# A change to a kernel

A Trainium2 kernel in raw Bass. Each change is traced through the code before it is run; then its result is given, and at the end why.

## The inputs

From the reference program:

~~~python
kernel_name = 'mk_dlrm_tower_d1_rec_r8_0800b3'
~~~

The reference program's inputs, by name, type and shape:

~~~text
r_dense_t: float32 [512, 256]
ids: int32 [512, 26]
tbl_0: float32 [1250, 64]
tbl_1: float32 [12500, 64]
tbl_2: float32 [12500, 64]
tbl_3: float32 [1250, 64]
tbl_4: float32 [1000, 64]
tbl_5: float32 [1000, 64]
tbl_6: float32 [12500, 64]
tbl_7: float32 [1250, 64]
tbl_8: float32 [1250, 64]
tbl_9: float32 [1250, 64]
tbl_10: float32 [1000, 64]
tbl_11: float32 [12500, 64]
tbl_12: float32 [1000, 64]
tbl_13: float32 [1000, 64]
tbl_14: float32 [1000, 64]
tbl_15: float32 [125000, 64]
tbl_16: float32 [1250, 64]
tbl_17: float32 [125000, 64]
tbl_18: float32 [1250, 64]
tbl_19: float32 [125000, 64]
tbl_20: float32 [12500, 64]
tbl_21: float32 [12500, 64]
tbl_22: float32 [1000, 64]
tbl_23: float32 [1000, 64]
tbl_24: float32 [12500, 64]
tbl_25: float32 [1000, 64]
W_top1: float32 [768, 512]
b_top1: float32 [512]
W_top2: float32 [512, 256]
b_top2: float32 [256]
W_top3: float32 [256, 1]
L0_rec_Wd: float32 [128, 256]
L0_rec_gd: float32 [128]
L0_rec_bd: float32 [128]
L0_rec_Ws: float32 [128, 64]
L0_rec_gs: float32 [128]
L0_rec_bs: float32 [128]
L0_rec_Wsi: float32 [32, 26]
L0_rec_gsi: float32 [32]
L0_rec_bsi: float32 [32]
L0_rec_Wl: float32 [512, 528]
L0_rec_gl: float32 [512]
L0_rec_bl: float32 [512]
~~~

## The kernel

This version passes the check below. Parts that the changes do not touch are left out, as marked.

~~~python
import numpy as np
import concourse.bass as bass
from concourse import mybir
from contextlib import ExitStack
BATCH = 512
N_SP = 26
D_SP = 64
E = 128
PROJ = 32
D_DENSE = 256
MAXD = 512
DIMS = 384
H1, H2 = 512, 256
EPS = 1e-5
P = 128
TILES = BATCH // P
HALF = P // 2
GROUPS = HALF * N_SP // P
CHUNKS = 4
EX = HALF // CHUNKS
SLOTS = 2 * EX // 4
COLS = EX * PROJ
LAST_OF = [((EX * (m + 1)) * N_SP - 1) // P for m in range(CHUNKS)]
PAIRS = [list(range(0 if m == 0 else LAST_OF[m - 1] + 1, LAST_OF[m] + 1)) for m in range(CHUNKS)]
NEEDS = [list(range(EX * m * N_SP // P, LAST_OF[m] + 1)) for m in range(CHUNKS)]
FIRST_EX = [P * g // N_SP for g in range(GROUPS)]
SPAN = max((P * g + P - 1) // N_SP - FIRST_EX[g] + 1 for g in range(GROUPS))
PAIR_CHUNKS = PROJ // 2 * PROJ // P
EXTRA = 2 + 2 * PROJ
GRAM = 2 + PROJ
DUP = PROJ // 2
ZB = 2 + (GRAM + DUP) * PROJ
def feature_pairs():
    k = 1 + np.arange(PAIR_CHUNKS)[:, None, None] * 4 + np.arange(4)[None, :, None]
    first = np.broadcast_to(np.arange(PROJ)[None, None, :], (PAIR_CHUNKS, 4, PROJ))
    return first.reshape(PAIR_CHUNKS, P), ((first + k) % PROJ).reshape(PAIR_CHUNKS, P), \
        np.broadcast_to(k, first.shape).reshape(PAIR_CHUNKS, P)
def example_order():
    order = np.zeros(P, np.int64)
    for b in range(P):
        half, m, i = b // HALF, b % HALF // EX, b % EX
        order[32 * (i % 4) + SLOTS * m + (EX // 4) * half + i // 4] = b
    return order
def dlrm_tower(nc, table, ids, setup_a, setup_b, w_pairs, w_dense_token, w_top1, w_top1_dense, w_top2, dense, w_dense, out):
    F32, BF16, I32 = mybir.dt.float32, mybir.dt.bfloat16, mybir.dt.int32
    ALU, ACT, AX = mybir.AluOpType, mybir.ActivationFunctionType, mybir.AxisListType
    HT = H1 // P
    ctx = ExitStack()
    with ctx:
        def sb(name, shape, dt=F32):
            return ctx.enter_context(nc.sbuf_tensor(name, shape, dt))
        def bank(name, cols=512):
            return ctx.enter_context(nc.psum_tensor(name, [P, cols], F32))
        def sem(name):
            return ctx.enter_context(nc.semaphore(name))
# ... lines 56 to 58 left out
        A = sb("setup_a_sb", [P, setup_a.shape[1]])
        B = sb("setup_b_sb", [P, setup_b.shape[1]])
        a_at, b_at = [0], [0]
        def part(of, at, n):
            at[0] += n
            return of[:, at[0] - n:at[0]]
# ... lines 65 to 77 left out
        gl = part(B, b_at, 3)
        bl = part(B, b_at, 3)
        b1 = part(B, b_at, HT)
# ... lines 81 to 86 left out
        ones = sb("ones", [P, P])
# ... lines 88 to 101 left out
        wx = sb("wx", [PROJ, MAXD])
        wf = sb("wf", [EXTRA, MAXD])
        m_sel = sb("m_sel", [P, PAIR_CHUNKS, EXTRA])
        m_tmp = sb("m_tmp", [P, PAIR_CHUNKS, EXTRA])
        m_x = sb("m_x", [PROJ, EXTRA])
        w1 = sb("w1", [P, 3, H1])
        w1_d = sb("w1_d", [P, 2, H1])
        w2 = sb("w2", [P, HT, H2])
        bias1 = sb("bias1", [P, HT])
        dn = sb("dn", [P, 2, BATCH])
        wd = sb("wd", [P, 2, E])
        xt = sb("xt", [P, BATCH])
        x_sq = sb("x_sq", [P, BATCH])
        x_std = sb("x_std", [P, BATCH])
        x_sum = sb("x_sum", [P, TILES])
        h1_dense = sb("h1_dense", [P, HT, BATCH])
        rows_t = sb("rows_t", [P, 4, P])
        prod = sb("prod", [P, 4, 2, D_SP])
        q_var = sb("q_var", [P, 4, 2])
# ... lines 121 to 145 left out
        p_g = bank("p_g")
        p_a = bank("p_a")
        p_b = bank("p_b")
        def sems(*names):
            return [ctx.enter_context(nc.semaphore(name)) for name in names]
        ids_in, a_in, b_in, wp_in, w1_in, w1_d_in, w2_in, dn_in = sems(
            "ids_in", "a_in", "b_in", "wp_in", "w1_in", "w1_d_in", "w2_in", "dn_in")
        ones_made, tok_ones_made, dve_step, idx_made = sems("ones_made", "tok_ones_made", "dve_step", "idx_made")
        ws_centred, col_sums, ws_ws, x_proj, x_var, x_squared, x_rooted, extra_done, sums_done, bias_done = sems(
            "ws_centred", "col_sums", "ws_ws", "x_proj", "x_var", "x_squared", "x_rooted", "extra_done", "sums_done",
            "bias_done")
        wsi_ready, wsc_ready, quad_ready, wd_ready, proj_ready, shift_ready, select_ready, x_ready = sems(
            "wsi_ready", "wsc_ready", "quad_ready", "wd_ready", "proj_ready", "shift_ready", "select_ready", "x_ready")
        dense_done, dense_out, pair_means, extra_mean, pairs_ready, wf_ready, bias_ready, top_ready = sems(
            "dense_done", "dense_out", "pair_means", "extra_mean", "pairs_ready", "wf_ready", "bias_ready", "top_ready")
        sums_out, = sems("sums_out")
        gathered = sems(*[f"gathered{m}" for m in range(CHUNKS)])
        rt_done, rt_out, q_done, prod_done, q_red, q_rooted, q_inverted, rows_scaled, mix_done, mix_out = sems(
            "rt_done", "rt_out", "q_done", "prod_done", "q_red", "q_rooted", "q_inverted", "rows_scaled",
            "mix_done", "mix_out")
        y_done, y_squared, y_red, y_rooted, y_inverted, tok_made, x_put, gram_done, gram_out = sems(
            "y_done", "y_squared", "y_red", "y_rooted", "y_inverted", "tok_made", "x_put", "gram_done", "gram_out")
        z_turned, zb_made, zt_done, zt_out, zc_done, zc_out, z_squared, z_summed, zvar_done, z_rooted = sems(
            "z_turned", "zb_made", "zt_done", "zt_out", "zc_done", "zc_out", "z_squared", "z_summed", "zvar_done",
            "z_rooted")
        z_inverted, h1_done, h1_scaled, h1_summed, h1_out, h2_done, h2_out, out_done, out_put, stored = sems(
            "z_inverted", "h1_done", "h1_scaled", "h1_summed", "h1_out", "h2_done", "h2_out", "out_done", "out_put",
            "stored")
        block = ctx.enter_context(nc.Block())
        def back(t, m, k):
            return (t, m - k) if k <= m else (t - 1, m - k + CHUNKS)
        def real(t, m=0):
            return not isinstance(t, int) or 0 <= t < TILES
        def n(t, m=0):
            return CHUNKS * t + m + 1
        def free_after(eng, sem, count):
            if not isinstance(count, int) or count > 0:
                eng.wait_ge(sem, count)
        def chunk_cols(g, m):
            lo = max(FIRST_EX[g], EX * m)
            hi = min((P * g + P - 1) // N_SP, EX * m + EX - 1) + 1
            return (lo - EX * m) * PROJ, (hi - EX * m) * PROJ, lo - FIRST_EX[g], hi - FIRST_EX[g]
        @block.sync
        def _(sp):
            sp.dma_start(ids_sb[:, :, :], ids).then_inc(ids_in, 16)
            sp.dma_start(A[:, :], setup_a).then_inc(a_in, 16)
            sp.dma_start(wd[:, :, :], w_dense).then_inc(dn_in, 16)
            sp.dma_start(dn[:, :, :], dense).then_inc(dn_in, 16)
            sp.dma_start(w1_d[:, :, :], w_top1_dense).then_inc(w1_d_in, 16)
            sp.dma_start(B[:, :], setup_b).then_inc(b_in, 16)
            sp.dma_start(wp[:, :, :], w_pairs).then_inc(wp_in, 16)
            sp.dma_start(wx[:, :], w_dense_token).then_inc(wp_in, 16)
            sp.wait_ge(gathered[0], 32 * len(PAIRS[0]))
            for k in range(3):
                sp.dma_start(w1[:, k, :], w_top1[:, k, :]).then_inc(w1_in, 16)
            for k in range(HT // 2):
                sp.dma_start(w2[:, 2 * k:2 * k + 2, :], w_top2[:, 2 * k:2 * k + 2, :]).then_inc(w2_in, 16)
            sp.wait_ge(out_put, TILES)
            sp.dma_start(out, y_sb[:, :]).then_inc(stored, 16)
            sp.wait_ge(stored, 16)
        @block.gpsimd
        def _(pool):
            pool.wait_ge(ids_in, 16)
            pool.tensor_tensor(idx[:, :, :], ids_sb[:, 0:TILES, :],
                               ids_sb[:, TILES:TILES + 1, :].broadcast_to([P, TILES, 2 * GROUPS]), ALU.add)\
                .then_inc(idx_made, 1)
            pool.wait_ge(idx_made, 1)
            for t in range(TILES):
                for m in range(CHUNKS):
                    if t:
                        pool.wait_ge(mix_done, n(t - 1, min(m + 1, CHUNKS - 1)))
                    for g in PAIRS[m]:
                        for half in range(2):
                            c = half * GROUPS + g
                            pool.indirect_dma_start(
                                out=rows[:, g, half, :], out_offset=None, in_=table,
                                in_offset=bass.IndirectOffsetOnAxis(ap=idx[:, t, c:c + 1], axis=0))\
                                .then_inc(gathered[m], 16)
        @block.tensor
        def _(pe):
            pe.wait_ge(ones_made, 1)
            pe.wait_ge(a_in, 16)
            pe.matmul(p_rt[:, 0:P], centre, ws2, start=True, stop=True)
            pe.matmul(p_rt[:, P:2 * P], ws2, centre, start=True, stop=True).then_inc(ws_centred, 1)
            pe.wait_ge(wsi_ready, 1)
            pe.matmul(p_q[0:9, 0:PROJ], ones[0:N_SP, 0:9], wsi_c[:, :], start=True, stop=True).then_inc(col_sums, 1)
            pe.wait_ge(wsc_ready, 1)
            pe.matmul(p_mix[:, 0:P], wsc[:, :], wsc[:, :], start=True, stop=True).then_inc(ws_ws, 1)
            pe.wait_ge(wd_ready, 1)
            pe.wait_ge(dn_in, 32)
            for k in range(2):
                mm = pe.matmul(p_a[:, :], wd[:, k, :], dn[:, k, :], start=(k == 0), stop=(k == 1))
            mm.then_inc(x_proj, 1)
            pe.wait_ge(x_squared, 1)
            pe.matmul(p_b[:, :], ones[:, :], x_sq[:, :], start=True, stop=True).then_inc(x_var, 1)
            def dense_share(h):
                at = {0: p_y[:, 0:BATCH], 1: p_y[:, BATCH:2 * BATCH], 2: p_g[:, :], 3: p_b[:, :]}[h]
                pe.wait_ge(w1_d_in, 16)
                if h == 3:
                    pe.wait_ge(x_rooted, 1)
                for k in range(2):
                    mm = pe.matmul(at, w1_d[:, k, h * P:(h + 1) * P], dn[:, k, :], start=(k == 0), stop=(k == 1))
                mm.then_inc(dense_done, 1)
            def extra_weights(chunks):
                pe.wait_ge(select_ready, 1)
                pe.wait_ge(dense_out, HT)
                for c in chunks:
                    pe.matmul(p_b[0:EXTRA, :], m_sel[:, c, :], wp[:, c, :], start=(c == 0), stop=False)
                if PAIR_CHUNKS - 1 in chunks:
                    pe.matmul(p_b[0:EXTRA, :], m_x[:, :], wx[:, :], start=False, stop=True).then_inc(extra_done, 1)
            def token_sums():
                pe.wait_ge(x_ready, TILES)
                for t in range(TILES):
                    mm = pe.matmul(p_a[:, t:t + 1], xt[:, t * P:(t + 1) * P], ones[:, 0:1], start=True, stop=True)
                mm.then_inc(sums_done, 1)
            def top_bias():
                pe.wait_ge(wf_ready, 1)
                pe.wait_ge(w1_in, 48)
                for h in range(HT):
                    for k in range(3):
                        mm = pe.matmul(p_b[:, h:h + 1], w1[:, k, h * P:(h + 1) * P], bl[:, k:k + 1],
                                       start=(k == 0), stop=(k == 2))
                mm.then_inc(bias_done, 1)
            def transpose_rows(t, m):
                pe.wait_ge(gathered[m], 32 * len(PAIRS[m]) * (t + 1))
                for i, g in enumerate(PAIRS[m]):
                    mm = pe.transpose(p_rt[:, i * P:(i + 1) * P],
                                      rows[:, g, :, :].rearrange("p h d -> p (h d)"), ident)
                mm.then_inc(rt_done, 1)
            def quad_rows(t, m):
                pe.wait_ge(rt_out, n(t, m))
                for i in range(len(PAIRS[m])):
                    mm = pe.matmul(p_q[:, i * P:(i + 1) * P], rows_t[:, i, :], quad[:, :], start=True, stop=True)
                mm.then_inc(q_done, 1)
            def mix_tables(t, m):
                pe.wait_ge(rows_scaled, n(t, m))
                for i, g in enumerate(NEEDS[m]):
                    lo, hi, j0, j1 = chunk_cols(g, m)
                    mm = pe.matmul(p_mix[:, lo:hi], rows[:, g, :, :].rearrange("p h d -> p (h d)"),
                                   proj[:, g, j0:j1, :], start=(i == 0), stop=(i == len(NEEDS[m]) - 1),
                                   skip_group_check=True)
                mm.then_inc(mix_done, 1)
            def widen(t, m):
                pe.wait_ge(mix_out, n(t, m))
                for half in range(2):
                    free_after(pe, tok_made, 2 * n(t, m) - 3 + half)
                    o = p_y[:, half * COLS:(half + 1) * COLS]
                    r = slice(half * D_SP, (half + 1) * D_SP)
                    pe.matmul(o, ws_g[r, :], mix[r, :], start=True, stop=False)
                    pe.matmul(o, shift_l[:, :], shift_r[:, :, :], start=False, stop=True).then_inc(y_done, 1)
            def token_products(t, m):
                pe.wait_ge(tok_made, 2 * n(t, m))
                pe.wait_ge(x_put, n(t, m))
                free_after(pe, gram_out, n(t, m) - 1)
                for b in range(2 * EX):
                    j, s = b % 4, (EX // 4) * (b // EX) + b % EX // 4
                    mm = pe.matmul(p_g[32 * j:32 * j + 32, s * GRAM:(s + 1) * GRAM], tok[:, m % 2, b, 2:GRAM],
                                   tok[:, m % 2, b, :], start=True, stop=True)
                mm.then_inc(gram_done, 1)
            def turn_features(t):
                pe.wait_ge(zb_made, t + 1)
                free_after(pe, out_put, t)
                pe.transpose(p_b[0:EXTRA, 0:P], zb[:, 0:EXTRA], ident)
                for c in range(PAIR_CHUNKS):
                    mm = pe.transpose(p_a[:, c * P:(c + 1) * P], zp[:, c * P:(c + 1) * P], ident)
                mm.then_inc(zt_done, 1)
            def interact(t):
                pe.wait_ge(zt_out, t + 1)
                for o in range(4):
                    for c in range(PAIR_CHUNKS):
                        pe.matmul(p_a[:, o * P:(o + 1) * P], wp[:, c, o * P:(o + 1) * P], zt[:, c, :],
                                  start=(c == 0), stop=False)
                    mm = pe.matmul(p_a[:, o * P:(o + 1) * P], wf[:, o * P:(o + 1) * P],
                                   zt[0:EXTRA, PAIR_CHUNKS, :], start=False, stop=True)
                mm.then_inc(zc_done, 1)
            def feature_variance(t):
                pe.wait_ge(z_summed, t + 1)
                pe.matmul(p_b[:, 0:P], ones[:, :], z_sum[:, :], start=True, stop=True).then_inc(zvar_done, 1)
            def top1(t):
                pe.wait_ge(zc_out, t + 1)
                for h in range(HT):
                    for k in range(3):
                        mm = pe.matmul(p_a[:, h * P:(h + 1) * P], w1[:, k, h * P:(h + 1) * P], zc[:, k, :],
                                       start=(k == 0), stop=(k == 2))
                mm.then_inc(h1_done, 1)
            def top2(t):
                pe.wait_ge(h1_out, t + 1)
                for o in range(H2 // P):
                    for k in range(HT):
                        mm = pe.matmul(p_b[:, o * P:(o + 1) * P], w2[:, k, o * P:(o + 1) * P], h1[:, k, :],
                                       start=(k == 0), stop=(k == HT - 1))
                mm.then_inc(h2_done, 1)
            def top3(t):
                pe.wait_ge(h2_out, t + 1)
                for k in range(H2 // P):
                    mm = pe.matmul(p_a[0:1, 0:P], w3[:, k:k + 1], h2[:, k, :], start=(k == 0), stop=(k == 1))
                mm.then_inc(out_done, 1)
            def step(t, m):
                before, third = back(t, m, 1), back(t, m, 3)
                if real(t):
                    transpose_rows(t, m)
                if m == 0 and isinstance(t, int) and t == 0:
                    dense_share(1)
                if m == 1 and real(t - 2):
                    feature_variance(t - 2)
                if real(*before):
                    mix_tables(*before)
                if m == 0 and real(t - 2):
                    interact(t - 2)
                if m == 2 and real(t - 2):
                    top2(t - 2)
                if real(t):
                    quad_rows(t, m)
                if m == 3 and real(t - 1):
                    turn_features(t - 1)
                if real(*third):
                    token_products(*third)
                if m == 1 and real(t - 2):
                    top1(t - 2)
                if m == 2 and real(t - 2):
                    top3(t - 2)
                if real(*before):
                    widen(*before)
            dense_share(0)
            pe.wait_ge(quad_ready, 1)
            pe.wait_ge(proj_ready, 1)
            step(0, 0)
            dense_share(2)
            dense_share(3)
            pe.wait_ge(dense_out, 2)
            pe.wait_ge(shift_ready, 1)
            step(0, 1)
            pe.wait_ge(proj_ready, 2)
            step(0, 2)
            extra_weights([0, 1])
            step(0, 3)
            extra_weights([2, 3])
            step(1, 0)
            token_sums()
            step(1, 1)
            top_bias()
            step(1, 2)
            pe.wait_ge(sums_out, 1)
            pe.wait_ge(bias_ready, 1)
            step(1, 3)
            pe.wait_ge(pairs_ready, PAIR_CHUNKS)
            pe.wait_ge(top_ready, 1)
            pe.wait_ge(w2_in, 32)
            with pe.Fori(2, TILES) as t:
                for m in range(CHUNKS):
                    step(t, m)
            for t in range(TILES, TILES + 2):
                for m in range(3 if t > TILES else CHUNKS):
                    step(t, m)
        @block.scalar
        def _(act):
            act.wait_ge(a_in, 16)
            act.activation(q_std[:, 0, 0:1], eps, ACT.Sqrt)
            act.wait_ge(x_proj, 1)
            act.activation(x_sq[:, :], p_a[:, :], ACT.Square, scale=float(E) ** -0.5).then_inc(x_squared, 1)
            act.wait_ge(x_var, 1)
            act.activation(x_std[:, :], p_b[:, :], ACT.Sqrt, bias=eps).then_inc(x_rooted, 1)
            def rows_out(t, m):
                act.wait_ge(rt_done, n(t, m))
                w = len(PAIRS[m]) * P
                act.activation(rows_t[:, 0:len(PAIRS[m]), :], p_rt[:, 0:w], ACT.Copy).then_inc(rt_out, 1)
            def mix_move(t, m):
                act.wait_ge(mix_done, n(t, m))
                act.activation(mix[:, :], p_mix[:, :], ACT.Copy).then_inc(mix_out, 1)
            def row_root(t, m):
                act.wait_ge(q_red, n(t, m))
                k = len(PAIRS[m])
                act.activation(q_std[:, 0:k, :], q_var[:, 0:k, :], ACT.Sqrt, bias=eps).then_inc(q_rooted, 1)
            def gram_move(t, m):
                if m == 0:
                    free_after(act, zb_made, t)
                act.wait_ge(gram_done, n(t, m))
                act.activation(grams[:, :, m * SLOTS:(m + 1) * SLOTS].rearrange("p c s -> p s c"),
                               p_g[:, 0:SLOTS * GRAM].rearrange("p (s c) -> p s c", c=GRAM),
                               ACT.Copy).then_inc(gram_out, 1)
            def put_dense_token(t, m):
                if isinstance(t, int):
                    act.wait_ge(x_ready, t + 1)
                src = xt[:, bass.ds(t * P, P)].rearrange("p (j s) -> p s j", j=4)[:, m * SLOTS:(m + 1) * SLOTS, :]
                act.activation(tok[:, m % 2, :, 0].rearrange("p (s j) -> p s j", j=4), src, ACT.Copy)\
                    .then_inc(x_put, 1)
            def square(t, m):
                for half in range(2):
                    act.wait_ge(y_done, 2 * n(t, m) - 1 + half)
                    act.activation(sq[:, half * COLS:(half + 1) * COLS], p_y[:, half * COLS:(half + 1) * COLS],
                                   ACT.Square, scale=float(PROJ) ** -0.5).then_inc(y_squared, 1)
            def token_root(t, m):
                act.wait_ge(y_red, 2 * n(t, m))
                act.activation(y_std[:, :], y_var[:, :], ACT.Sqrt, bias=eps).then_inc(y_rooted, 1)
            def dense_move(h):
                act.wait_ge(dense_done, h + 1)
                at = {0: p_y[:, 0:BATCH], 1: p_y[:, BATCH:2 * BATCH], 2: p_g[:, :], 3: p_b[:, :]}[h]
                act.activation(h1_dense[:, h, :], at, ACT.Copy).then_inc(dense_out, 1)
            def centre_extra():
                act.wait_ge(extra_mean, 1)
                act.activation(wf[:, :], p_b[0:EXTRA, :], ACT.Identity, bias=less_mean_x).then_inc(wf_ready, 1)
            def scale_pairs(c):
                act.wait_ge(pair_means, 1)
                act.wait_ge(extra_done, 1)
                act.activation(wp[:, c, :], wp[:, c, :], ACT.Identity, bias=less_mean[:, c:c + 1],
                               scale=aa[:, c:c + 1]).then_inc(pairs_ready, 1)
            def finish_top():
                act.wait_ge(bias_ready, 1)
                for h in range(HT):
                    act.activation(h1_dense[:, h, :], h1_dense[:, h, :], ACT.Identity, bias=bias1[:, h:h + 1])
                for k in range(3):
                    i = act.activation(w1[:, k, :], w1[:, k, :], ACT.Copy, scale=gl[:, k:k + 1])
                i.then_inc(top_ready, 1)
            def features_out(t):
                act.wait_ge(zt_done, t + 1)
                act.activation(zt[:, 0:PAIR_CHUNKS, :], p_a[:, :], ACT.Copy)
                act.activation(zt[0:EXTRA, PAIR_CHUNKS, :], p_b[0:EXTRA, 0:P], ACT.Copy).then_inc(zt_out, 1)
            def interactions_out(t):
                act.wait_ge(zc_done, t + 1)
                act.activation(zc[:, :, :], p_a[:, :], ACT.Copy).then_inc(zc_out, 1)
                act.wait_ge(zc_out, t + 1)
                act.activation(z_sq[:, :, :], zc[:, :, :], ACT.Square, scale=float(MAXD) ** -0.5).then_inc(z_squared, 1)
            def feature_root(t):
                act.wait_ge(zvar_done, t + 1)
                act.activation(z_std[:, :], p_b[:, 0:P], ACT.Sqrt, bias=eps).then_inc(z_rooted, 1)
            def relu1(t):
                act.wait_ge(h1_summed, t + 1)
                act.activation(h1[:, :, :], h1_pre[:, :, :], ACT.Relu).then_inc(h1_out, 1)
            def relu2(t):
                act.wait_ge(h2_done, t + 1)
                for o in range(H2 // P):
                    i = act.activation(h2[:, o, :], p_b[:, o * P:(o + 1) * P], ACT.Relu, bias=b2[:, o:o + 1])
                i.then_inc(h2_out, 1)
            def outputs(t):
                act.wait_ge(out_done, t + 1)
                act.activation(y_sb[:, bass.ds(t * P, P)], p_a[0:1, 0:P], ACT.Copy).then_inc(out_put, 1)
            def step(t, m):
                before, second, third = (back(t, m, k) for k in (1, 2, 3))
                if real(t):
                    rows_out(t, m)
                if m == 1 and real(t - 2):
                    feature_root(t - 2)
                if real(*second):
                    token_root(*second)
                if real(*before):
                    mix_move(*before)
                if m == 0 and real(t - 2):
                    interactions_out(t - 2)
                if m == 2 and real(t - 2):
                    relu2(t - 2)
                if m == 3 and real(t - 1):
                    features_out(t - 1)
                if real(t):
                    row_root(t, m)
                if real(*third):
                    gram_move(*third)
                if m == 2 and real(t - 2):
                    outputs(t - 2)
                if real(*before):
                    put_dense_token(*before)
                    square(*before)
                if m == 1 and real(t - 2):
                    relu1(t - 2)
            dense_move(0)
            step(0, 0)
            for h in range(1, HT):
                dense_move(h)
            for m in range(1, CHUNKS):
                step(0, m)
            step(1, 0)
            centre_extra()
            scale_pairs(0)
            scale_pairs(1)
            step(1, 1)
            scale_pairs(2)
            scale_pairs(3)
            step(1, 2)
            step(1, 3)
            finish_top()
            with act.Fori(2, TILES) as t:
                for m in range(CHUNKS):
                    step(t, m)
            for t in range(TILES, TILES + 2):
                for m in range(3 if t > TILES else CHUNKS):
                    step(t, m)
        @block.vector
        def _(dve):
            steps = [0]
            def done(i):
                steps[0] += 1
                i.then_inc(dve_step, 1)
                dve.wait_ge(dve_step, steps[0])
            dve.memset(ones[:, :], 1.0).then_inc(ones_made, 1)
            dve.memset(tok[:, :, :, 1], 1.0)
            done(dve.memset(zb[:, 1:2], 1.0))
# ... lines 541 to 543 left out
            done(dve.tensor_scalar(mean_t, mean_t, 1.0 / PROJ, None, ALU.mult))
            dve.tensor_scalar(wsi_c[:, :], wsi_t, mean_t, None, ALU.subtract).then_inc(wsi_ready, 1)
            dve.wait_ge(ws_centred, 1)
            dve.tensor_copy(wsc[:, :], p_rt[:, 0:P]).then_inc(wsc_ready, 1)
# ... lines 548 to 558 left out
            def make_proj(g0, g1):
                wide = [P, g1 - g0, SPAN, PROJ]
                dve.tensor_tensor(proj[:, g0:g1, :, :], wsi_rows[:, g0:g1, :].unsqueeze(2).broadcast_to(wide),
                                  own[:, g0:g1, :].unsqueeze(3).broadcast_to(wide), ALU.mult).then_inc(proj_ready, 1)
# ... lines 563 to 580 left out
            dve.tensor_copy(shift_r[:, :, :], split[:, 0, E:E + PROJ].unsqueeze(1).broadcast_to([9, EX, PROJ]))\
                .then_inc(shift_ready, 1)
            def dense_token(t):
                at = slice(t * P, (t + 1) * P)
                dve.wait_ge(x_rooted, 1)
                done(dve.reciprocal(xt[:, at], x_std[:, at]))
                done(dve.tensor_tensor(xt[:, at], xt[:, at], p_a[:, at], ALU.mult))
                dve.tensor_scalar(xt[:, at], xt[:, at], gd, bd, ALU.mult, ALU.add).then_inc(x_ready, 1)
            def selectors():
                dve.wait_ge(b_in, 16)
                dve.tensor_tensor(ac, gb[:, 0, :], gb[:, 3, :], ALU.mult)
                dve.tensor_tensor(ca, gb[:, 1, :], gb[:, 2, :], ALU.mult)
                dve.tensor_tensor(cc, gb[:, 2, :], gb[:, 3, :], ALU.mult)
                done(dve.tensor_tensor(aa, gb[:, 0, :], gb[:, 1, :], ALU.mult))
                wide = [P, PAIR_CHUNKS, EXTRA]
                done(dve.tensor_tensor(m_sel[:, :, :], hot[:, 0, :, :], ac.unsqueeze(2).broadcast_to(wide), ALU.mult))
                for w, s in ((1, ca), (2, cc)):
                    done(dve.tensor_tensor(m_tmp[:, :, :], hot[:, w, :, :], s.unsqueeze(2).broadcast_to(wide), ALU.mult))
                    done(dve.tensor_tensor(m_sel[:, :, :], m_sel[:, :, :], m_tmp[:, :, :], ALU.add))
                done(dve.tensor_scalar(m_x[:, :], hot_x[:, 0, :], gb_x[:, 0:1], None, ALU.mult))
                dve.wait_ge(wp_in, 32)
                dve.scalar_tensor_tensor(out=m_x[:, :], in0=hot_x[:, 1, :], scalar=gb_x[:, 1:2], in1=m_x[:, :],
                                         op0=ALU.mult, op1=ALU.add).then_inc(select_ready, 1)
            def pair_sums(chunks):
                for c in chunks:
                    i = dve.tensor_reduce(row_sum[:, c:c + 1], wp[:, c, :], AX.X, ALU.add)
                if PAIR_CHUNKS - 1 in chunks:
                    done(i)
                    dve.scalar_tensor_tensor(out=less_mean, in0=row_sum, scalar=-1.0 / MAXD, in1=aa, op0=ALU.mult,
                                             op1=ALU.mult).then_inc(pair_means, 1)
            def extra_sums():
                dve.wait_ge(extra_done, 1)
                done(dve.tensor_reduce(row_sum_x, p_b[0:EXTRA, :], AX.X, ALU.add))
                dve.tensor_scalar(less_mean_x, row_sum_x, -1.0 / MAXD, None, ALU.mult).then_inc(extra_mean, 1)
            def scale_rows(t, m):
                k, g0 = len(PAIRS[m]), PAIRS[m][0]
                here = rows[:, g0:g0 + k, :, :]
                dve.wait_ge(q_done, n(t, m))
                dve.tensor_tensor(prod[:, 0:k, :, :], p_q[:, 0:k * P].rearrange("p (g h d) -> p g h d", h=2, d=D_SP),
                                  here, ALU.mult).then_inc(prod_done, 1)
                dve.wait_ge(prod_done, n(t, m))
                dve.tensor_reduce(q_var[:, 0:k, :], prod[:, 0:k, :, :], AX.X, ALU.add).then_inc(q_red, 1)
                dve.wait_ge(q_rooted, n(t, m))
                dve.reciprocal(q_inv[:, 0:k, :], q_std[:, 0:k, :]).then_inc(q_inverted, 1)
                dve.wait_ge(q_inverted, n(t, m))
                dve.tensor_tensor(here, here, q_inv[:, 0:k, :].unsqueeze(3).broadcast_to([P, k, 2, D_SP]),
                                  ALU.mult).then_inc(rows_scaled, 1)
            def token_variance(t, m):
                for half in range(2):
                    dve.wait_ge(y_squared, 2 * n(t, m) - 1 + half)
                    dve.tensor_reduce(y_var[:, half * EX:(half + 1) * EX],
                                      sq[:, half * COLS:(half + 1) * COLS].rearrange("p (b q) -> p b q", q=PROJ),
                                      AX.X, ALU.add).then_inc(y_red, 1)
            def make_tokens(t, m):
                dve.wait_ge(y_rooted, n(t, m))
                dve.reciprocal(y_inv[:, :], y_std[:, :]).then_inc(y_inverted, 1)
                dve.wait_ge(y_inverted, n(t, m))
                free_after(dve, gram_done, n(t, m) - 2)
                for half in range(2):
                    b = slice(half * EX, (half + 1) * EX)
                    dve.tensor_tensor(tok[:, m % 2, b, 2:GRAM],
                                      p_y[:, half * COLS:(half + 1) * COLS].rearrange("p (b q) -> p b q", q=PROJ),
                                      y_inv[:, b].unsqueeze(2).broadcast_to([P, EX, PROJ]), ALU.mult)\
                        .then_inc(tok_made, 1)
            def features(t):
                dve.wait_ge(gram_out, n(t, CHUNKS - 1))
                free_after(dve, zt_done, t)
                dve.transpose(zb[:, 2:2 + GRAM * PROJ], grams[:, :, :].rearrange("p c s -> p (c s)"))\
                    .then_inc(z_turned, 1)
                dve.wait_ge(z_turned, 2 * t + 1)
                dve.tensor_copy(zb[:, 0:1], x_sum[:, bass.ds(t, 1)])
                at = 2 + GRAM * PROJ
                dve.tensor_copy(zb[:, at:at + DUP * PROJ], zb[:, 2 + 2 * PROJ:2 + (2 + DUP) * PROJ])\
                    .then_inc(z_turned, 1)
                dve.wait_ge(z_turned, 2 * t + 2)
                base = zb[:, EXTRA + PROJ:EXTRA + PROJ + 1]
                diagonals = bass.AP(base.tensor, base.offset, [base.ap[0], [PROJ, PROJ // 2], [PROJ + 1, PROJ]])
                dve.tensor_copy(zp[:, :].rearrange("p (k q) -> p k q", q=PROJ), diagonals).then_inc(zb_made, 1)
            def sum_squares(t):
                dve.wait_ge(z_squared, t + 1)
                dve.tensor_reduce(z_sum[:, :], z_sq[:, :, :].rearrange("p o b -> p b o"), AX.X, ALU.add)\
                    .then_inc(z_summed, 1)
            def invert_deviation(t):
                dve.wait_ge(z_rooted, t + 1)
                dve.reciprocal(z_inv[:, :], z_std[:, :]).then_inc(z_inverted, 1)
            def first_layer(t):
                dve.wait_ge(z_inverted, t + 1)
                dve.wait_ge(h1_done, t + 1)
                free_after(dve, h1_out, t)
                dve.tensor_tensor(h1_pre[:, :, :], p_a[:, :].rearrange("p (h b) -> p h b", h=HT),
                                  z_inv[:, :].unsqueeze(1).broadcast_to([P, HT, P]), ALU.mult).then_inc(h1_scaled, 1)
                dve.wait_ge(h1_scaled, t + 1)
                dve.tensor_tensor(h1_pre[:, :, :], h1_pre[:, :, :], h1_dense[:, :, bass.ds(t * P, P)], ALU.add)\
                    .then_inc(h1_summed, 1)
            def step(t, m):
                before, second = (back(t, m, k) for k in (1, 2))
                if real(*second):
                    make_tokens(*second)
                if m == 1 and real(t - 2):
                    invert_deviation(t - 2)
                if real(t):
                    scale_rows(t, m)
                if m == 0 and real(t - 2):
                    sum_squares(t - 2)
                if m == 1 and real(t - 2):
                    first_layer(t - 2)
                if m == 2 and real(t - 1):
                    features(t - 1)
                if real(*before):
                    token_variance(*before)
            dve.wait_ge(b_in, 16)
            dense_token(0)
            step(0, 0)
            make_proj(LAST_OF[0] + 1, GROUPS)
            step(0, 1)
            selectors()
            step(0, 2)
            dense_token(1)
            pair_sums([0, 1])
            step(0, 3)
            dense_token(2)
            dense_token(3)
            pair_sums([2, 3])
            step(1, 0)
            extra_sums()
            step(1, 1)
            dve.wait_ge(sums_done, 1)
            dve.tensor_copy(x_sum[:, :], p_a[:, 0:TILES]).then_inc(sums_out, 1)
            step(1, 2)
            dve.wait_ge(bias_done, 1)
            dve.tensor_tensor(bias1[:, :], p_b[:, 0:HT], b1, ALU.add).then_inc(bias_ready, 1)
            step(1, 3)
            dve.wait_ge(top_ready, 1)
            with dve.Fori(2, TILES) as t:
                for m in range(CHUNKS):
                    step(t, m)
            for t in range(TILES, TILES + 2):
                for m in range(2 if t > TILES else CHUNKS):
                    step(t, m)
def kernel(**inputs):
    import concourse.bacc as bacc
    from concourse.bass_utils import run_bass_kernel_spmd
# ... lines 723 to 726 left out
    def cols(*parts):
        out = []
        for p in parts:
            p = np.asarray(p, np.float32).reshape(p.shape[0], -1)
            out.append(np.concatenate([p, np.zeros((P - p.shape[0], p.shape[1]), np.float32)]))
        return np.ascontiguousarray(np.concatenate(out, axis=1))
    def halves(v, k):
        return v.reshape(k, P).T
    flat = np.arange(GROUPS * P).reshape(GROUPS, P)
    of_table, of_example = flat % N_SP, flat // N_SP
    offsets = np.tile(starts[of_table].T, (1, 2))
# ... lines 738 to 772 left out
    w1 = x["W_top1"]
    w1, w1_dense = (w.reshape(-1, P, H1).transpose(1, 0, 2) for w in (w1[:DIMS], w1[MAXD:]))
# ... lines 775 to 782 left out
    args = [nc.dram_tensor(k, v.shape, mybir.dt.from_np(v.dtype), kind="ExternalInput").ap()
            for k, v in arrays.items()]
    out = nc.dram_tensor("out_y", (1, BATCH), mybir.dt.float32, kind="ExternalOutput").ap()
# ... lines 786 to 792 left out
~~~

## The check

Each version is built for the chip and then run in the instruction-level simulator with its race detector on. The run must end, and the outputs must be finite and agree with the reference within bounds. A version can fail by a data race, a semaphore race, a deadlock, NaN or inf, wrong values, a read of memory that it has not written, or a refusal by the build. The simulator fills memory that was never written with NaN and refuses most reads of bytes that still belong to an earlier tile.

## Change 1, to the kernel above

~~~diff
--- before.py
+++ after.py
@@ -13,6 +13,7 @@
 H1, H2 = 512, 256
 EPS = 1e-5
 P = 128
+WAKE = 10
 TILES = BATCH // P
 HALF = P // 2
 GROUPS = HALF * N_SP // P
@@ -108,6 +109,7 @@
         w1_d = sb("w1_d", [P, 2, H1])
         w2 = sb("w2", [P, HT, H2])
         bias1 = sb("bias1", [P, HT])
+        bias_row = sb("bias_row", [1, H1])
         dn = sb("dn", [P, 2, BATCH])
         wd = sb("wd", [P, 2, E])
         xt = sb("xt", [P, BATCH])
@@ -158,7 +160,8 @@
             "wsi_ready", "wsc_ready", "quad_ready", "wd_ready", "proj_ready", "shift_ready", "select_ready", "x_ready")
         dense_done, dense_out, pair_means, extra_mean, pairs_ready, wf_ready, bias_ready, top_ready = sems(
             "dense_done", "dense_out", "pair_means", "extra_mean", "pairs_ready", "wf_ready", "bias_ready", "top_ready")
-        sums_out, = sems("sums_out")
+        sums_out, bias_out, bias_turned = sems("sums_out", "bias_out", "bias_turned")
+        share_ready, = sems("share_ready")
         gathered = sems(*[f"gathered{m}" for m in range(CHUNKS)])
         rt_done, rt_out, q_done, prod_done, q_red, q_rooted, q_inverted, rows_scaled, mix_done, mix_out = sems(
             "rt_done", "rt_out", "q_done", "prod_done", "q_red", "q_rooted", "q_inverted", "rows_scaled",
@@ -224,6 +227,8 @@
         @block.tensor
         def _(pe):
             pe.wait_ge(ones_made, 1)
+            for _ in range(WAKE):
+                pe.matmul(p_b[:, 0:P], ones[:, :], ones[:, :], start=True, stop=True)
             pe.wait_ge(a_in, 16)
             pe.matmul(p_rt[:, 0:P], centre, ws2, start=True, stop=True)
             pe.matmul(p_rt[:, P:2 * P], ws2, centre, start=True, stop=True).then_inc(ws_centred, 1)
@@ -248,7 +253,8 @@
                 mm.then_inc(dense_done, 1)
             def extra_weights(chunks):
                 pe.wait_ge(select_ready, 1)
-                pe.wait_ge(dense_out, HT)
+                pe.wait_ge(bias_ready, 1)
+                pe.wait_ge(wp_in, 32)
                 for c in chunks:
                     pe.matmul(p_b[0:EXTRA, :], m_sel[:, c, :], wp[:, c, :], start=(c == 0), stop=False)
                 if PAIR_CHUNKS - 1 in chunks:
@@ -259,13 +265,18 @@
                     mm = pe.matmul(p_a[:, t:t + 1], xt[:, t * P:(t + 1) * P], ones[:, 0:1], start=True, stop=True)
                 mm.then_inc(sums_done, 1)
             def top_bias():
-                pe.wait_ge(wf_ready, 1)
+                pe.wait_ge(dense_out, HT)
+                pe.wait_ge(b_in, 16)
                 pe.wait_ge(w1_in, 48)
+                for k in range(3):
+                    mm = pe.matmul(p_b[0:1, :], bl[:, k:k + 1], w1[:, k, :], start=(k == 0), stop=(k == 2))
+                mm.then_inc(bias_done, 1)
+            def turn_bias():
+                pe.wait_ge(bias_out, 1)
                 for h in range(HT):
-                    for k in range(3):
-                        mm = pe.matmul(p_b[:, h:h + 1], w1[:, k, h * P:(h + 1) * P], bl[:, k:k + 1],
-                                       start=(k == 0), stop=(k == 2))
-                mm.then_inc(bias_done, 1)
+                    mm = pe.matmul(p_b[:, h:h + 1], bias_row[:, h * P:(h + 1) * P], ones[0:1, 0:1],
+                                   start=True, stop=True)
+                mm.then_inc(bias_turned, 1)
             def transpose_rows(t, m):
                 pe.wait_ge(gathered[m], 32 * len(PAIRS[m]) * (t + 1))
                 for i, g in enumerate(PAIRS[m]):
@@ -345,7 +356,7 @@
                 if real(t):
                     transpose_rows(t, m)
                 if m == 0 and isinstance(t, int) and t == 0:
-                    dense_share(1)
+                    dense_share(2)
                 if m == 1 and real(t - 2):
                     feature_variance(t - 2)
                 if real(*before):
@@ -369,27 +380,28 @@
             dense_share(0)
             pe.wait_ge(quad_ready, 1)
             pe.wait_ge(proj_ready, 1)
+            dense_share(1)
             step(0, 0)
-            dense_share(2)
             dense_share(3)
             pe.wait_ge(dense_out, 2)
             pe.wait_ge(shift_ready, 1)
             step(0, 1)
+            top_bias()
             pe.wait_ge(proj_ready, 2)
             step(0, 2)
+            turn_bias()
             extra_weights([0, 1])
             step(0, 3)
             extra_weights([2, 3])
             step(1, 0)
             token_sums()
             step(1, 1)
-            top_bias()
             step(1, 2)
             pe.wait_ge(sums_out, 1)
-            pe.wait_ge(bias_ready, 1)
+            pe.wait_ge(wf_ready, 1)
             step(1, 3)
             pe.wait_ge(pairs_ready, PAIR_CHUNKS)
-            pe.wait_ge(top_ready, 1)
+            pe.wait_ge(top_ready, 3)
             pe.wait_ge(w2_in, 32)
             with pe.Fori(2, TILES) as t:
                 for m in range(CHUNKS):
@@ -449,13 +461,17 @@
                 act.wait_ge(extra_done, 1)
                 act.activation(wp[:, c, :], wp[:, c, :], ACT.Identity, bias=less_mean[:, c:c + 1],
                                scale=aa[:, c:c + 1]).then_inc(pairs_ready, 1)
-            def finish_top():
+            def bias_move():
+                act.wait_ge(bias_done, 1)
+                act.activation(bias_row[:, :], p_b[0:1, :], ACT.Copy).then_inc(bias_out, 1)
+            def add_bias(blocks):
                 act.wait_ge(bias_ready, 1)
-                for h in range(HT):
-                    act.activation(h1_dense[:, h, :], h1_dense[:, h, :], ACT.Identity, bias=bias1[:, h:h + 1])
-                for k in range(3):
-                    i = act.activation(w1[:, k, :], w1[:, k, :], ACT.Copy, scale=gl[:, k:k + 1])
-                i.then_inc(top_ready, 1)
+                for h in blocks:
+                    act.activation(h1_dense[:, h, :], h1_dense[:, h, :], ACT.Identity, bias=bias1[:, h:h + 1])\
+                        .then_inc(share_ready, 1)
+            def scale_top(k):
+                act.wait_ge(bias_done, 1)
+                act.activation(w1[:, k, :], w1[:, k, :], ACT.Copy, scale=gl[:, k:k + 1]).then_inc(top_ready, 1)
             def features_out(t):
                 act.wait_ge(zt_done, t + 1)
                 act.activation(zt[:, 0:PAIR_CHUNKS, :], p_a[:, :], ACT.Copy)
@@ -479,7 +495,7 @@
             def outputs(t):
                 act.wait_ge(out_done, t + 1)
                 act.activation(y_sb[:, bass.ds(t * P, P)], p_a[0:1, 0:P], ACT.Copy).then_inc(out_put, 1)
-            def step(t, m):
+            def step(t, m, between=None):
                 before, second, third = (back(t, m, k) for k in (1, 2, 3))
                 if real(t):
                     rows_out(t, m)
@@ -501,27 +517,31 @@
                     gram_move(*third)
                 if m == 2 and real(t - 2):
                     outputs(t - 2)
+                if between:
+                    between()
                 if real(*before):
                     put_dense_token(*before)
                     square(*before)
                 if m == 1 and real(t - 2):
                     relu1(t - 2)
             dense_move(0)
+            dense_move(1)
             step(0, 0)
-            for h in range(1, HT):
-                dense_move(h)
-            for m in range(1, CHUNKS):
-                step(0, m)
-            step(1, 0)
+            dense_move(2)
+            dense_move(3)
+            step(0, 1)
+            bias_move()
+            step(0, 2)
+            step(0, 3, lambda: add_bias([0, 1]))
+            step(1, 0, lambda: add_bias([2, 3]))
             centre_extra()
+            step(1, 1, lambda: scale_top(0))
             scale_pairs(0)
+            step(1, 2, lambda: scale_top(1))
             scale_pairs(1)
-            step(1, 1)
+            step(1, 3, lambda: scale_top(2))
             scale_pairs(2)
             scale_pairs(3)
-            step(1, 2)
-            step(1, 3)
-            finish_top()
             with act.Fori(2, TILES) as t:
                 for m in range(CHUNKS):
                     step(t, m)
@@ -598,10 +618,10 @@
                     done(dve.tensor_tensor(m_tmp[:, :, :], hot[:, w, :, :], s.unsqueeze(2).broadcast_to(wide), ALU.mult))
                     done(dve.tensor_tensor(m_sel[:, :, :], m_sel[:, :, :], m_tmp[:, :, :], ALU.add))
                 done(dve.tensor_scalar(m_x[:, :], hot_x[:, 0, :], gb_x[:, 0:1], None, ALU.mult))
-                dve.wait_ge(wp_in, 32)
                 dve.scalar_tensor_tensor(out=m_x[:, :], in0=hot_x[:, 1, :], scalar=gb_x[:, 1:2], in1=m_x[:, :],
                                          op0=ALU.mult, op1=ALU.add).then_inc(select_ready, 1)
             def pair_sums(chunks):
+                dve.wait_ge(wp_in, 32)
                 for c in chunks:
                     i = dve.tensor_reduce(row_sum[:, c:c + 1], wp[:, c, :], AX.X, ALU.add)
                 if PAIR_CHUNKS - 1 in chunks:
@@ -612,6 +632,9 @@
                 dve.wait_ge(extra_done, 1)
                 done(dve.tensor_reduce(row_sum_x, p_b[0:EXTRA, :], AX.X, ALU.add))
                 dve.tensor_scalar(less_mean_x, row_sum_x, -1.0 / MAXD, None, ALU.mult).then_inc(extra_mean, 1)
+            def finish_bias():
+                dve.wait_ge(bias_turned, 1)
+                dve.tensor_tensor(bias1[:, :], p_b[:, 0:HT], b1, ALU.add).then_inc(bias_ready, 1)
             def scale_rows(t, m):
                 k, g0 = len(PAIRS[m]), PAIRS[m][0]
                 here = rows[:, g0:g0 + k, :, :]
@@ -643,6 +666,10 @@
                                       y_inv[:, b].unsqueeze(2).broadcast_to([P, EX, PROJ]), ALU.mult)\
                         .then_inc(tok_made, 1)
             def features(t):
+                if isinstance(t, int) and t == 0:
+                    dve.wait_ge(sums_done, 1)
+                    dve.tensor_copy(x_sum[:, :], p_a[:, 0:TILES]).then_inc(sums_out, 1)
+                    dve.wait_ge(sums_out, 1)
                 dve.wait_ge(gram_out, n(t, CHUNKS - 1))
                 free_after(dve, zt_done, t)
                 dve.transpose(zb[:, 2:2 + GRAM * PROJ], grams[:, :, :].rearrange("p c s -> p (c s)"))\
@@ -672,7 +699,7 @@
                 dve.wait_ge(h1_scaled, t + 1)
                 dve.tensor_tensor(h1_pre[:, :, :], h1_pre[:, :, :], h1_dense[:, :, bass.ds(t * P, P)], ALU.add)\
                     .then_inc(h1_summed, 1)
-            def step(t, m):
+            def step(t, m, between=None):
                 before, second = (back(t, m, k) for k in (1, 2))
                 if real(*second):
                     make_tokens(*second)
@@ -686,31 +713,25 @@
                     first_layer(t - 2)
                 if m == 2 and real(t - 1):
                     features(t - 1)
+                if between:
+                    between()
                 if real(*before):
                     token_variance(*before)
             dve.wait_ge(b_in, 16)
             dense_token(0)
+            selectors()
             step(0, 0)
             make_proj(LAST_OF[0] + 1, GROUPS)
-            step(0, 1)
-            selectors()
-            step(0, 2)
-            dense_token(1)
+            step(0, 1, lambda: dense_token(1))
+            step(0, 2, lambda: finish_bias())
             pair_sums([0, 1])
-            step(0, 3)
-            dense_token(2)
-            dense_token(3)
+            step(0, 3, lambda: dense_token(2))
             pair_sums([2, 3])
-            step(1, 0)
-            extra_sums()
-            step(1, 1)
-            dve.wait_ge(sums_done, 1)
-            dve.tensor_copy(x_sum[:, :], p_a[:, 0:TILES]).then_inc(sums_out, 1)
+            step(1, 0, lambda: dense_token(3))
+            step(1, 1, lambda: extra_sums())
             step(1, 2)
-            dve.wait_ge(bias_done, 1)
-            dve.tensor_tensor(bias1[:, :], p_b[:, 0:HT], b1, ALU.add).then_inc(bias_ready, 1)
             step(1, 3)
-            dve.wait_ge(top_ready, 1)
+            dve.wait_ge(share_ready, HT)
             with dve.Fori(2, TILES) as t:
                 for m in range(CHUNKS):
                     step(t, m)
~~~

### Trace

1. The hunks in order:
   - `WAKE = 10`.
   - New SBUF `bias_row [1, H1]`.
   - New semaphores `bias_out`, `bias_turned`, `share_ready`.
   - Tensor: ten matmuls into `p_b[:, 0:P]`.
   - `extra_weights` waits on `bias_ready` and `wp_in` instead of `dense_out`.
   - `top_bias` becomes a row in `p_b[0:1, :]`; the new `turn_bias` writes `p_b[:, h:h+1]`.
   - `dense_share` 1 and 2 each move earlier.
   - Tensor call order: `top_bias` after step(0,1), `turn_bias` after step(0,2), then `wf_ready` and `top_ready` 3.
   - Scalar: new `bias_move`; `finish_top` splits into `add_bias` and `scale_top`; `step` gains `between`; call order changes.
   - Vector: the `wp_in` wait moves to `pair_sums`; new `finish_bias`; the `x_sum` copy goes into `features(0)`; `step` gains `between`; call order changes; last wait is `share_ready` HT.

2. Wake matmuls. They read `ones` after `pe.wait_ge(ones_made, 1)`. The next users of `p_b` are the Tensor write for `x_var` and Scalar's read behind `x_var`. The Trainium skill states that matmuls complete in program order, so that increment covers the wake writes.

3. Dense shares. Does `dense_done` still number the blocks correctly? Tensor issues 0, 1, then 2 inside step(0,0), then 3. Scalar moves 0 and 1, runs step(0,0), then moves 2 and 3. `dense_out` reaches 2 after both `p_y` halves have been read, and `pe.wait_ge(dense_out, 2)` stands before step(0,1), whose `widen(0,0)` is the first to overwrite `p_y`. `p_g` is next written by `token_products(0,0)` in step(0,3), behind `top_bias`'s `dense_out` HT.

4. The `p_b` chain:
   - `dense_share(3)` is read by `dense_move(3)`, giving `dense_out` 4.
   - `top_bias` waits for 4 and writes row 0; `bias_done`.
   - `bias_move` copies `p_b[0:1, :]` to `bias_row`; `bias_out`.
   - `turn_bias` waits and writes four columns; `bias_turned`.
   - `finish_bias` reads `p_b[:, 0:HT]`; `bias_ready`.
   - `extra_weights` waits on `bias_ready`.

   Each bank handover has a wait. Shapes: lhsT [128,1] with rhs [128,512] gives [1,512]; lhsT `bias_row` [1,128] with `ones[0:1, 0:1]` gives [128,1]. One bank each, fp32. Each column's `start=True` clears bits but not data, so the earlier columns survive.

5. Operand readiness. `bl` is behind `b_in` and `w1` behind `w1_in` 48, the full count of three DMAs. `scale_top` overwrites `w1` behind `bias_done`, after Tensor's reads; its `gl` comes from B, which Tensor had already waited for. `add_bias` rereads `h1_dense`, written by Scalar itself. Same-engine order would not be enough, but `bias_ready` descends from `dense_out` HT, so the writes have landed. `m_x` does not read `wp`. `wp` now has waits in both of its first readers.

6. Early waits, traced for a cycle. Step(0,2) on Vector: `make_tokens(0,0)` needs `y_rooted` 1, supplied by Scalar's step(0,2) after `token_variance(0,0)` in Vector's step(0,1). Next comes `scale_rows(0,2)`, then `between` waits for `bias_turned`. Tensor reaches `turn_bias` after `widen(0,1)`, which needs `tok_made` 1 and 2 and `mix_out` 2; all lie before that wait. `bias_move` follows Scalar's step(0,1) and Tensor's `top_bias` follows its step(0,1), so the bias chain moves.

7. Scalar's step(0,3) with `add_bias([0, 1])` needs `bias_ready`, made in Vector's step(0,2), before the `q_red` 4 that Scalar has already consumed there. Step(1,0) with `add_bias([2, 3])` is likewise free.

8. Now `centre_extra`. Scalar's order is `step(1, 0, lambda: add_bias([2, 3]))`, `centre_extra()`, `step(1, 1, lambda: scale_top(0))`. `centre_extra` begins with `act.wait_ge(extra_mean, 1)`. The only producer is `extra_sums`, now called by Vector as `step(1, 1, lambda: extra_sums())`. Where in Vector's step(1,1) does `between()` stand? After `make_tokens(*second)`, `scale_rows(t, m)` and the optional parts. Does any of those need a Scalar result from beyond `centre_extra`?

9. By hand, t=1, m=1: `back(1, 1, 2)` has k=2 > m=1, so it returns (0, 1-2+4) = (0, 3). `make_tokens(0,3)` starts with `dve.wait_ge(y_rooted, n(t, m))`, with n(0,3) = 4. `y_rooted` rises only in Scalar's `token_root(*second)`:
   - step(0,2): (0,0), value 1.
   - step(0,3): (0,1), value 2.
   - step(1,0): (0,2), value 3.
   - step(1,1): (0,3), value 4.

   The fourth increment is inside Scalar's step(1,1), behind `centre_extra()`.

10. So Scalar holds at `extra_mean` 1 with `y_rooted` at 3, and Vector holds at `y_rooted` 4 with `extra_mean` at 0. Could another place supply either? `extra_mean` is incremented only in `extra_sums`, `y_rooted` only in `token_root`. `scale_rows(1,1)` also stands before `between()` and needs `q_rooted` 6, which comes from `row_root(1,1)` in the same Scalar step, a second edge of the cycle. In the earlier code `extra_sums()` ran between Vector's step(1,0) and step(1,1), needing only `extra_done`, so no such edge existed.

11. Does anything fail before that point? Tensor's `extra_done` is issued in `extra_weights([2, 3])`, before its step(1,0), with `wp_in` 32 and `bias_ready` met. `dense_token(3)` in Vector's step(1,0) supplies `x_ready` 4, which `token_sums` waits for. `dense_token` reads `p_a` while no other engine uses that bank. Vector's step(1,0) takes `y_rooted` 3 and `q_rooted` 5, both from Scalar's step(1,0), so both engines do arrive at the cycle.

12. Remaining places. The `x_sum` copy in `features(0)` waits on `sums_done`, and Tensor waits on `sums_out` before `turn_features(0)` rewrites `p_a`; sound. `wf_ready` precedes that function's write to `p_b`. `top_ready` 3 and `share_ready` 4 match their increments. `setup_a`/`setup_b` slices are partly left out; nothing found rests on them.

13. Weighing: the bias chain and bank handovers are ordered, and no race was found ahead of step(1,1). The Scalar/Vector cycle of `extra_mean` against `y_rooted` does not depend on timing, so it is met on every schedule. The forecast is a deadlock on the way into step(1,1).

Verdict before the run: it deadlocks (chance of passing: 2 in 100).

### Result

The version deadlocked.

~~~text
DeadlockException: Deadlock detected!
simulate(): machine quiescent with 28 timeline(s) still parked — deadlock:
  core 0 I-1451: parked on SemWait { wait: SyncWait { sync_type: semaphore, id: 133, ant_name: Some("extra_mean"), wait_mode: sem_ge_imm, wait_value: Some(1), wait_reg: None }, receive_overhead_ns: 8 }
  core 0 I-1909: parked on SemWait { wait: SyncWait { sync_type: semaphore, id: 159, ant_name: Some("y_rooted"), wait_mode: sem_ge_imm, wait_value: Some(4), wait_reg: None }, receive_overhead_ns: 7 }
  core 0 I-236: parked on SemWait { wait: SyncWait { sync_type: semaphore, id: 154, ant_name: Some("mix_done"), wait_mode: sem_ge_imm, wait_value: Some(6), wait_reg: None }, receive_overhead_ns: 8 }
[cut]
~~~

## Trying a fix

Steps 9 and 10 found it: Scalar's `centre_extra` is the park on `extra_mean` 1, Vector's `make_tokens(0, 3)` that on `y_rooted` 4. Pool's `mix_done` 6 is downstream; the rest is cut. Scalar's step(1, 1) must precede `centre_extra`, which keeps `extra_sums` where the change put it.

~~~diff
--- before.py
+++ after.py
@@ -535,6 +535,6 @@
             step(0, 3, lambda: add_bias([0, 1]))
             step(1, 0, lambda: add_bias([2, 3]))
+            step(1, 1, lambda: scale_top(0))
             centre_extra()
-            step(1, 1, lambda: scale_top(0))
             scale_pairs(0)
             step(1, 2, lambda: scale_top(1))
~~~

Scalar's step(1, 1) needs nothing from `extra_mean`, so it supplies `y_rooted` 4 and `q_rooted` 6, and Vector reaches `extra_sums`. The risk is a later `wf_ready`: Tensor waits for it only before step(1, 3), and Scalar gives it before its own step(1, 2), so no new cycle appears. `p_b` is not rewritten before that wait. A second fault hidden behind the deadlock remains possible, but the later waits and counts agree. Chance of passing: 91 in 100.

The patched version passed the check.

The run confirms that the cycle was the version's only fault under the check; the patched version was not run on a chip. The patch cures it by one swap on Scalar and keeps every other part of the change; `wf` is now written after Scalar's step(1, 1). "Scalar's step(1, 1) must precede `centre_extra`" is too strong: calling `extra_sums()` on Vector before its step(1, 1), as in the earlier code, would also break the cycle.

## Why change 1 failed

The deciding rule comes from the code: each engine's stream meets its waits in order, so a callback's increment cannot come before the waits that stand ahead of it in the same step. Before the change the same `centre_extra()` line was safe, because Vector called `extra_sums()` between its step(1,0) and step(1,1). A chip would hang too, as the Trainium skill's page "Debugging Trainium Hangs" names unsatisfiable semaphore waits as a cause; not run.

The trace in hindsight. Steps 8 to 10 decided it and hold: they place `between()` after `make_tokens(0,3)`, and the message bears out their count. Step 10's second edge, through `scale_rows(1,1)`, is real in the code; the message stops Vector at the first edge and does not show it, and the same moved line removes both. The result settles step 11, that both engines arrive at the cycle. The patched version, which keeps the rest of the change, bears out within the simulator what steps 4 to 7 say of the bias chain and step 12 of the `x_sum` move, though no run tested those hunks alone.

To carry over. When a producer is moved inside another engine's pipelined step through a callback, list the waits that stand before the callback in that step, and check that none of their increments has to come, directly or through another engine, after the consumer's wait for the producer.
